# A change to a kernel

A Trainium2 kernel in raw Bass. Each change is traced through the code before it is run; then its result is given, and at the end why.

## The inputs

From the reference program:

~~~python
kernel_name = 'mk_hybrid_d1_jaxref_r8_04bc92'
~~~

The reference program's inputs, by name, type and shape:

~~~text
L0_attn_a_x: float32 [4, 1024, 128]
L0_attn_a_W_q: float32 [128, 64]
L0_attn_a_W_k: float32 [128, 64]
L0_attn_a_W_v: float32 [128, 64]
L0_attn_a_W_o: float32 [64, 128]
L0_attn_b_time_decay: float32 [128]
L0_attn_b_time_mix_k: float32 [128]
L0_attn_b_time_mix_v: float32 [128]
L0_attn_b_time_mix_r: float32 [128]
L0_attn_b_Wk: float32 [128, 128]
L0_attn_b_Wv: float32 [128, 128]
L0_attn_b_Wr: float32 [128, 128]
L0_attn_b_Wo: float32 [128, 128]
L0_ffn_router_W: float32 [128, 8]
L0_ffn_router_b: float32 [8]
L0_ffn_W1: float32 [8, 128, 512]
L0_ffn_b1: float32 [8, 512]
L0_ffn_W2: float32 [8, 512, 128]
L0_ffn_b2: float32 [8, 128]
~~~

## The kernel

This version passes the check below. Parts that the changes do not touch are left out, as marked.

~~~python
from contextlib import ExitStack
import concourse.bass as bass
from concourse import mybir
ALU = mybir.AluOpType
ACT = mybir.ActivationFunctionType
F32 = mybir.dt.float32
BF16 = mybir.dt.bfloat16
I32 = mybir.dt.int32
AX_X = mybir.AxisListType.X
P = 128
GT = 4
EPS = 1e-5
ROUND = 16582912.0
NB = 3
ND = 16
NW = 8
RW = 132
RSTD = P
NMR = P + 1
GATE = P + 2
IDC = P + 3
NOWHERE = 65536
NORM_BATCHES = [[0], [1], [2, 3], [4, 5], [6, 7]]
ROUTE_BATCHES = [[0], [1], [2], [3], [4], [5], [6, 7]]
STAGES = [(3, 9), (5, 8), (6, 22)]
CHOOSE_AT, COUNT_AT, TABLE_AT = 2, 4, 5
def after(eng, sem, n):
    if n > 0:
        eng.wait_ge(sem, n)
def batch_of(batches, g):
    return next(b for b, groups in enumerate(batches) if g in groups)
def batch_ending(batches, g):
    return next((b for b, groups in enumerate(batches) if groups[-1] == g), None)
def hybrid_block(nc, x, w_q, w_k, w_v, w_o, time_decay, mix_v, mix_r, rw_v, rw_r, rw_o,
                 router_w, router_b, w1b, w2, b2, out):
    B, T, D = x.shape
    H = w_q.shape[1]
    E, _, W1C = w1b.shape
    DF = w2.shape[1]
    assert D == P and 2 * H == P
    TOK = B * T
    NT = TOK // P
    NG = NT // GT
    assert T // P // GT == 2
    assert NORM_BATCHES[-1][-1] == ROUTE_BATCHES[-1][-1] == NG - 1
    C = DF // P
    ST = NT + E - 1
    GW = GT * P
    YC = P + 1 + E
    VC = H + E
    KC = VC + H
    LASTB = len(ROUTE_BATCHES) - 1
    LASTG = NG - 1
# ... lines 54 to 57 left out
    CAP = TOK + P
    SPARE = E - 1
    SR = E * CAP + SPARE * P
    x_tok = x.rearrange("b t d -> (b t) d")
    out_tok = out.rearrange("b t d -> (b t) d")
    sorted_rows = [nc.dram_tensor(f"sorted{l}", [SR, RW], F32).ap() for l in range(2)]
    x_mid = nc.dram_tensor("x_mid", [TOK, D], F32).ap()
    x_src = [x_tok, x_mid]
    x_new = [x_mid, out_tok]
    with ExitStack() as ctx:
        def sb(name, shape, dt=F32):
            return ctx.enter_context(nc.sbuf_tensor(name, shape, dt))
        def sem(name):
            return ctx.enter_context(nc.semaphore(name))
        def psum(name, shape):
            return ctx.enter_context(nc.psum_tensor(name, shape, F32))
# ... lines 74 to 83 left out
        before = sb("before", [P, P], BF16)
        ones_bf = sb("ones_bf", [P, P], BF16)
        ones_col = sb("ones_col", [P, 1])
        neg_half = sb("neg_half", [P, 2 * GT])
        unread = sb("unread", [P, 2 * GT])
        rev8 = sb("rev8", [P, E])
        cap8 = sb("cap8", [P, E])
        slot_p = sb("slot_p", [1, ST])
        wraw = sb("wraw", [P, 3 * H + E])
        wc = sb("wc", [P, 3 * H + E])
        wo_lo = sb("wo_lo", [H, D])
        woT = sb("woT", [P, H])
        wox = sb("wox", [P, YC])
        vec = sb("vec", [P, 3])
        mix_c = sb("mix_c", [P, 2])
        edec = sb("edec", [P, 1])
        decay = sb("decay", [P, 1])
        rwv = sb("rwv", [P, P])
        rwr = sb("rwr", [P, P])
        rwo = sb("rwo", [P, P])
        rwoT = sb("rwoT", [P, P])
        wx = sb("wx", [P, 2, P])
        wp = sb("wp", [P, 2, P])
        rtb = sb("rtb", [P, E])
        b2b = sb("b2b", [P, E, D])
        w2s = sb("w2s", [P, E, C, D])
        rows = sb("rows", [P, NT, RW])
        stats1 = sb("stats1", [P, NT, 6])
        stats2 = sb("stats2", [P, NT, 6])
        mv1 = sb("mv1", [P, NT, 2])
        mv2 = sb("mv2", [P, NT, 2])
        nmean1 = sb("nmean1", [P, NT])
        nmean2 = sb("nmean2", [P, NT])
        veps1 = sb("veps1", [P, NT])
        veps2 = sb("veps2", [P, NT])
        rstd1 = sb("rstd1", [P, NT])
        std1 = sb("std1", [P, NT])
        nmr1 = sb("nmr1", [P, NT])
        xn = [sb(f"xn{p}", [P, GT, D]) for p in range(2)]
        xnT = [sb(f"xnT{p}", [P, GW]) for p in range(2)]
        x2T = [sb(f"x2T{p}", [P, GW]) for p in range(2)]
        ex = sb("ex", [P, GW])
        rl = sb("rl", [P, GW])
        qk = [sb(f"qk{p}", [P, GW]) for p in range(2)]
        vT = [sb(f"vT{p}", [VC, GW]) for p in range(2)]
        kv = [sb(f"kv{p}", [P, GT, KC]) for p in range(2)]
        zT = [sb(f"zT{p}", [H, GW]) for p in range(2)]
        op = [sb(f"op{p}", [P, GW]) for p in range(2)]
        am = sb("am", [P, GT, P])
        state = [sb(f"state{p}", [H, GT, H]) for p in range(2)]
        dmax = sb("dmax", [P, NT])
        rden = sb("rden", [P, NT])
        sc = [sb(f"sc{p}", [P, 1 + GW]) for p in range(2)]
        sg = sb("sg", [P, GT, D])
        tm = sb("tm", [P, GT, D])
        lold = sb("lold", [P, NT, E])
        lnew = sb("lnew", [P, NT, E])
        lsum = sb("lsum", [P, NT, E])
        ls = sb("ls", [P, NT, E])
        lg = sb("lg", [P, NT, E])
        mx = sb("mx", [P, NT])
        ld = sb("ld", [P, NT, E])
        le = sb("le", [P, NT, E])
        sm = sb("sm", [P, NT])
        rv = sb("rv", [P, NT, E])
        top = sb("top", [P, NT])
        oh = sb("oh", [P, NT, E], BF16)
        posb = [sb(f"posb{b}", [P, GT * len(groups) + 1, E]) for b, groups in enumerate(ROUTE_BATCHES)]
        pick = sb("pick", [P, NT, E])
        place = sb("place", [P, NT], I32)
        tot = sb("tot", [1, len(STAGES), E])
        ntile = sb("ntile", [1, len(STAGES), 2, E])
        gone = sb("gone", [1, len(STAGES), E + 1])
        left = sb("left", [1, len(STAGES), E])
        cumt = sb("cumt", [1, len(STAGES), E])
        jump = sb("jump", [1, len(STAGES), 3, E])
        taken = sb("taken", [1, len(STAGES), 3, E])
        past = sb("past", [1, ST, E])
        prod = sb("prod", [1, ST, E])
# ... lines 163 to 167 left out
        pad16 = sb("pad16", [16, P // 16, RW])
        xs = [sb(f"xs{b}", [P, RW]) for b in range(ND)]
        xsn = [sb(f"xsn{b}", [P, D]) for b in range(NB)]
        xsT = [sb(f"xsT{b}", [P, P]) for b in range(NB)]
        w1s = [sb(f"w1s{b}", [P, W1C]) for b in range(NW)]
        hT = [sb(f"hT{b}", [P, C, P]) for b in range(NB)]
        ys = [sb(f"ys{b}", [P, D]) for b in range(ND)]
        s_const = sem("s_const")
# ... lines 176 to 188 left out
        BOTH = "st1 rs1 xn xT xTe st2 rs2 lead oh pos posb place xnew lgs".split()
        AS = {n: sem(f"a_{n}") for n in BOTH + ("qkp vp rel v phi z zq kvT kv scores am upd state o oe y "
                                                "dmax rden lold lnew").split()}
        BS = {n: sem(f"b_{n}") for n in BOTH + "scan mix sig vm x2T x2Te logits lnew".split()}
# ... lines 193 to 201 left out
        s_fill = [sem(f"s_fill{l}") for l in range(2)]
        s_sent = [[sem(f"s_sent{l}{s}") for s in range(len(STAGES))] for l in range(2)]
        s_xs = [sem(f"s_xs{b}") for b in range(ND)]
        s_w1 = [sem(f"s_w1_{b}") for b in range(NW)]
        s_sct = [sem(f"s_sct{b}") for b in range(ND)]
        s_xsn = sem("s_xsn")
        s_xsT = sem("s_xsT")
        s_xsTe = sem("s_xsTe")
# ... lines 210 to 216 left out
        def stage_of_batch(b):
            return next(s for s, (last, _) in enumerate(STAGES) if b <= last)
        def stage_slots(s):
            first = sum(n for _, n in STAGES[:s])
            return range(first, first + STAGES[s][1])
        def stage_of_slot(i):
            return next(s for s in range(len(STAGES)) if i in stage_slots(s))
        def rows_of_stage(s):
            return GT * sum(len(groups) for b, groups in enumerate(ROUTE_BATCHES) if stage_of_batch(b) == s)
        def tiles(g):
            return slice(g * GT, (g + 1) * GT)
        def span(groups):
            return slice(groups[0] * GT, (groups[-1] + 1) * GT)
        def val(t):
            return rows[:, t, 0:D]
        def column(c, t):
            return rows[:, t, c:c + 1].rearrange("p t o -> p (t o)")
        def per_tile(a, n):
            return a.unsqueeze(2).to_broadcast([P, n, E])
        def dmas(l, i, nbuf):
            return 16 * (l * len(range(i % nbuf, ST, nbuf)) + i // nbuf + 1)
        def ring_total(l, b, nbuf):
            return 16 * l * len(range(b, ST, nbuf))
        def in_16(a):
            return a.rearrange("(p r) w -> p r w", p=16)
        def fill_rows(eng, l, e):
            r = eng.value_load(ends[0:1, e:e + 1], min_val=0, max_val=E * CAP - P)
            eng.dma_start(in_16(sorted_rows[l][bass.ds(r, P), :]), pad16[:]).then_inc(s_fill[l], 16)
        block = ctx.enter_context(nc.Block())
        @block.sync
        def _(sp):
            def load_x(l, g):
                src = x_src[l].rearrange("(n p) d -> p n d", p=P)
                sp.dma_start(rows[:, tiles(g), 0:D], src[:, tiles(g), :]).then_inc(s_x_in[g], 16)
            def load_xs(l, i):
                after(sp, s_sct[i % ND], dmas(l, i, ND) - 16)
                r = sp.value_load(rtab[0:1, i:i + 1], min_val=0, max_val=SR - P)
                sp.dma_start(xs[i % ND][:], sorted_rows[l][bass.ds(r, P), :]).then_inc(s_xs[i % ND], 16)
            for l in range(2):
                load_x(l, 0)
# ... lines 257 to 265 left out
                if l == 0:
# ... lines 267 to 276 left out
                    for spare_of in range(2):
                        for n in range(SPARE):
                            sp.dma_start(in_16(sorted_rows[spare_of][E * CAP + n * P:E * CAP + (n + 1) * P, :]),
                                         pad16[:]).then_inc(s_spare, 16)
                for s in range(len(STAGES)):
                    if s == len(STAGES) - 1:
                        sp.wait_ge(s_ends[l], 1)
                        for e in range(E):
# ... lines 285 to 294 left out
        def _(pool):
            nc.gpsimd.memset(neg_half[:], -0.5)
            nc.gpsimd.memset(ident[:], 0.0)
            nc.gpsimd.memset(center[:], -1.0 / P)
            nc.gpsimd.memset(ones_col[:], 1.0).then_inc(s_memset, 1)
            pool.wait_ge(s_memset, 1)
            nc.gpsimd.affine_select(out=ident[:], in_=ident[:], compare_op=ALU.not_equal, fill=1.0, base=0,
                                    pattern=[[-1, P]], channel_multiplier=1)
            nc.gpsimd.affine_select(out=center[:], in_=center[:], compare_op=ALU.not_equal, fill=1.0 - 1.0 / P,
                                    base=0, pattern=[[-1, P]], channel_multiplier=1).then_inc(s_const, 1)
            def late_constants():
# ... lines 306 to 311 left out
                nc.gpsimd.memset(pad16[:, :, IDC:IDC + 1].bitcast(I32), NOWHERE).then_inc(s_pad, 1)
                pool.wait_ge(s_pad, 1)
                nc.gpsimd.affine_select(out=causal[:], in_=causal[:], compare_op=ALU.is_ge, fill=0.0, base=0,
                                        pattern=[[1, P]], channel_multiplier=-1)
                nc.gpsimd.affine_select(out=before[:], in_=before[:], compare_op=ALU.is_gt, fill=0.0, base=0,
                                        pattern=[[1, P]], channel_multiplier=-1)
                nc.gpsimd.iota(rev8[:], pattern=[[-1, E]], base=E, channel_multiplier=0,
                               allow_small_or_imprecise_dtypes=True)
                nc.gpsimd.iota(cap8[:], pattern=[[CAP, E]], base=0, channel_multiplier=0,
                               allow_small_or_imprecise_dtypes=True)
                for s, (_, slots) in enumerate(STAGES):
                    first = stage_slots(s)[0]
                    nc.gpsimd.iota(slot_p[:, first:first + slots], pattern=[[P, slots]], base=0,
                                   channel_multiplier=0, allow_small_or_imprecise_dtypes=True)
                nc.gpsimd.iota(column(IDC, slice(0, NT)).bitcast(I32), pattern=[[P, NT]], base=0,
                               channel_multiplier=1).then_inc(s_const, 1)
            def scales(S, b):
                groups = NORM_BATCHES[b]
                t = span(groups)
                n = GT * len(groups)
                pool.wait_ge(S["st1"], 2 * (groups[-1] + 1))
                if S is BS:
                    nc.gpsimd.tensor_scalar(nmean1[:, t], mv1[:, t, 0], -1.0, None, ALU.mult)
                nc.gpsimd.tensor_scalar(veps1[:, t], mv1[:, t, 1], EPS, None, ALU.add).then_inc(S["rs1"], 1)
                pool.wait_ge(S["rs1"], 3 * b + 1)
                nc.gpsimd.tensor_tensor(rstd1[:, t], veps1[:, t], neg_half[:, 0:n], ALU.pow).then_inc(S["rs1"], 1)
                pool.wait_ge(S["rs1"], 3 * b + 2)
                if S is AS:
                    nc.gpsimd.tensor_tensor(std1[:, t], veps1[:, t], rstd1[:, t], ALU.mult).then_inc(S["rs1"], 1)
                else:
                    nc.gpsimd.tensor_tensor(nmr1[:, t], nmean1[:, t], rstd1[:, t], ALU.mult).then_inc(S["rs1"], 1)
            def row_scales(S, b):
                groups = ROUTE_BATCHES[b]
                t = span(groups)
                n = GT * len(groups)
                pool.wait_ge(S["st2"], 2 * (groups[-1] + 1))
                nc.gpsimd.tensor_scalar(nmean2[:, t], mv2[:, t, 0], -1.0, None, ALU.mult)
                nc.gpsimd.tensor_scalar(veps2[:, t], mv2[:, t, 1], EPS, None, ALU.add).then_inc(S["rs2"], 1)
                pool.wait_ge(S["rs2"], 3 * b + 1)
                nc.gpsimd.tensor_tensor(column(RSTD, t), veps2[:, t], neg_half[:, 0:n], ALU.pow).then_inc(S["rs2"], 1)
                pool.wait_ge(S["rs2"], 3 * b + 2)
                nc.gpsimd.tensor_tensor(column(NMR, t), nmean2[:, t], column(RSTD, t), ALU.mult
                                        ).then_inc(S["rs2"], 1)
            def z_dot_q(g):
                p = g % 2
                pool.wait_ge(AS["z"], g + 1)
                pool.wait_ge(AS["phi"], g + 1)
                after(pool, AS["y"], g - 1)
                nc.gpsimd.tensor_tensor(op[p][0:H, :], zT[p][:], qk[p][0:H, :], ALU.mult).then_inc(AS["zq"], 1)
            def old_logits(g):
                pool.wait_ge(AS["kv"], g + 1)
                pool.wait_ge(AS["rs1"], 3 * (batch_of(NORM_BATCHES, g) + 1))
                nc.gpsimd.tensor_tensor(lold[:, tiles(g)], kv[g % 2][:, :, H:VC], per_tile(std1[:, tiles(g)], GT),
                                        ALU.mult).then_inc(AS["lold"], 1)
            def rows_ready(l, S, g):
                b = batch_of(ROUTE_BATCHES, g)
                pool.wait_ge(S["xnew"], g + 1)
                pool.wait_ge(S["rs2"], 3 * (b + 1))
                pool.wait_ge(s_gate[l], 2 * (b + 1))
                pool.wait_ge(S["place"], b + 1)
            def send_tile(l, t):
                b = batch_of(ROUTE_BATCHES, t // GT)
                pool.indirect_dma_start(sorted_rows[l], bass.IndirectOffsetOnAxis(ap=place[:, t:t + 1], axis=0),
                                        rows[:, t, :], None).then_inc(s_sent[l][stage_of_batch(b)], 16)
            def send(l, S, g, half=None):
                if half != 1:
                    rows_ready(l, S, g)
                for t in range(g * GT + (GT // 2 if half == 1 else 0), (g + 1) * GT - (GT // 2 if half == 0 else 0)):
                    send_tile(l, t)
            def scatter(l, i):
                b = i % ND
                pool.wait_ge(s_ys, l * ST + i + 1)
                pool.indirect_dma_start(x_new[l], bass.IndirectOffsetOnAxis(ap=xs[b][:, IDC:IDC + 1].bitcast(I32),
                                                                            axis=0),
                                        ys[b][:], None, bounds_check=TOK - 1, oob_is_err=False
                                        ).then_inc(s_sct[b], 16)
            def experts(l):
                for i in range(ST):
                    scatter(l, i)
                    if i == COUNT_AT - 1:
                        for g in ROUTE_BATCHES[LASTB]:
                            send(l, (AS, BS)[l], g)
            def first_indirect():
                pool.indirect_dma_start(x_new[0], bass.IndirectOffsetOnAxis(ap=pad[:, IDC:IDC + 1].bitcast(I32), axis=0),
                                        pad[:, 0:P], None, bounds_check=TOK - 1, oob_is_err=False
                                        ).then_inc(s_sent[0][0], 16)
            scales(AS, 0)
            late_constants()
            for b in range(1, len(NORM_BATCHES) - 1):
                scales(AS, b)
            first_indirect()
            for k in range(NG + 1):
                if k == 2:
                    scales(AS, len(NORM_BATCHES) - 1)
                if (b := batch_ending(ROUTE_BATCHES, k - 3)) is not None:
                    row_scales(AS, b)
                if 0 <= k - 1 < NG:
# ... lines 409 to 420 left out
            for k in range(NG + 1):
                if k == 1:
                    scales(BS, 3)
                    scales(BS, 4)
                if (b := batch_ending(ROUTE_BATCHES, k - 2)) is not None:
                    row_scales(BS, b)
                if k - 3 >= 0:
# ... lines 428 to 431 left out
        def _(act):
# ... lines 433 to 436 left out
            def fetch_table(function):
                act.wait_ge(s_memset, 1)
                nc.scalar.activation(unread[:], neg_half[:], function)
            def norm(S, g):
                p = g % 2
                b = batch_of(NORM_BATCHES, g)
                act.wait_ge(S["rs1"], 3 * b + (2 if S is AS else 3))
                after(act, S["xT"], g - 1)
                for j in range(GT):
                    t = g * GT + j
                    if S is AS:
                        last = nc.scalar.activation(xn[p][:, j], val(t), ACT.Copy, scale=rstd1[:, t:t + 1])
                    else:
                        last = nc.scalar.activation(xn[p][:, j], val(t), ACT.Identity, bias=nmr1[:, t:t + 1],
                                                    scale=rstd1[:, t:t + 1])
                last.then_inc(S["xn"], 1)
            def evac_xT(S, g, read):
                act.wait_ge(S["xT"], g + 1)
                after(act, S[read], g - 1)
                nc.scalar.copy(xnT[g % 2][:], bank[0][:]).then_inc(S["xTe"], 1)
            def lexp(l, S, b):
                t = span(ROUTE_BATCHES[b])
                act.wait_ge(S["lead"], b + 1)
                nc.scalar.activation(le[:, t], ld[:, t], ACT.Exp).then_inc(s_le[l], 1)
            def phi_parts(g):
                act.wait_ge(AS["qkp"], g + 1)
                after(act, AS["phi"], g)
                nc.scalar.activation(ex[:], bank[1][:], ACT.Exp)
                nc.scalar.activation(rl[:], bank[1][:], ACT.Relu).then_inc(AS["rel"], 1)
            def evac_v(g):
                act.wait_ge(AS["vp"], g + 1)
                after(act, AS["kvT"], g - 1)
                nc.scalar.copy(vT[g % 2][:], bank[2][0:VC, :]).then_inc(AS["v"], 1)
            def evac_kv(g):
                act.wait_ge(AS["kvT"], g + 1)
                after(act, AS["o"], g - 1)
                after(act, AS["lold"], g - 1)
                nc.scalar.copy(kv[g % 2][:, :, VC:KC], bank[1][:, 0:GT * H].rearrange("p (j c) -> p j c", j=GT))
                nc.scalar.copy(kv[g % 2][:, :, 0:VC], bank[3][:, 0:GT * VC].rearrange("p (j c) -> p j c", j=GT)
                               ).then_inc(AS["kv"], 1)
            def evac_o(g):
                act.wait_ge(AS["o"], g + 1)
                after(act, AS["y"], g - 1)
                nc.scalar.copy(op[g % 2][H:P, :], bank[5][H:P, :]).then_inc(AS["oe"], 1)
            def output_weights():
                act.wait_ge(s_wc_pe, 2)
                nc.scalar.copy(woT[:], bank[3][:, 0:H]).then_inc(s_wc_act, 1)
                act.wait_ge(s_wc_pe, 3)
                nc.scalar.copy(wox[H:P, D + 1:YC], bank[3][H:P, H:H + E]).then_inc(s_wc_act, 1)
            def load_w1(l, i):
                after(act, s_rA, l * ST + i - NW + 1)
                after(act, s_rD, l * ST + i - NW + 1)
                act.wait_ge(s_etab[l], 2 * (stage_of_slot(i) + 1))
                e = act.value_load(etab[0:1, i:i + 1], min_val=0, max_val=E - 1)
                act.dma_start(w1s[i % NW][:], w1b[bass.ds(e, 1)].rearrange("o d f -> (o d) f")
                              ).then_inc(s_w1[i % NW], 16)
            def attn_slot(k):
# ... lines 494 to 506 left out
                if 0 <= k - 1 < NG:
                    evac_o(k - 1)
                if (b := batch_ending(ROUTE_BATCHES, k - 3)) is not None and b < LASTB:
                    lexp(0, AS, b)
            def gates_of_mix(g):
                act.wait_ge(BS["mix"], g + 1)
                after(act, BS["vm"], g)
                src = mix_pair[g % 2][:].rearrange("t b (j w d) -> t b j w d", j=2, w=2)
                for i in range(2):
                    last = nc.scalar.activation(sg[:, 2 * i:2 * i + 2], src[:, i, :, 1], ACT.Tanh, scale=0.5)
                last.then_inc(BS["sig"], 1)
            def evac_x2T(g):
                act.wait_ge(BS["x2T"], g + 1)
                after(act, BS["logits"], g - 1)
                nc.scalar.copy(x2T[g % 2][:], bank[3][:]).then_inc(BS["x2Te"], 1)
            def mix_slot(k):
# ... lines 523 to 531 left out
                if 0 <= k - 1 < NG:
                    evac_x2T(k - 1)
                if (b := batch_ending(ROUTE_BATCHES, k - 2)) is not None and b < LASTB:
                    lexp(1, BS, b)
            def experts(l):
                def evac_xs(i):
                    act.wait_ge(s_xsT, l * ST + i + 1)
                    after(act, s_hD, l * ST + i - NB + 1)
                    nc.scalar.copy(xsT[i % NB][:], bank[i % 2][:, 0:P]).then_inc(s_xsTe, 1)
                def relu(i):
                    act.wait_ge(s_hA, l * ST + i + 1)
                    after(act, s_ye, l * ST + i - NB + 1)
                    for c in range(C // 2):
                        last = nc.scalar.activation(hT[i % NB][:, c], bank[2 + i % 2][:, c * P:(c + 1) * P], ACT.Relu,
                                                    bias=w1s[i % NW][:, DF + c:DF + c + 1])
                    last.then_inc(s_rA, 1)
# ... lines 548 to 558 left out
                        lexp(l, (AS, BS)[l], LASTB)
                    if i - 2 + NW < ST:
                        load_w1(l, i - 2 + NW)
            fetch_table(ACT.Exp)
            norm(AS, 0)
            act.wait_ge(s_wc_pe, 1)
            nc.scalar.copy(wc[:], bank[1][:, 0:3 * H + E]).then_inc(s_wc_act, 1)
            evac_xT(AS, 0, "vp")
            norm(AS, 1)
            for k in range(NG + 1):
                attn_slot(k)
                if k == 0:
                    output_weights()
                if k == 1:
                    act.wait_ge(s_wmix, 16 * 6)
                    nc.scalar.activation(edec[:], vec[:, 0:1], ACT.Exp).then_inc(s_decay, 1)
                    act.wait_ge(s_decay, 1)
                    nc.scalar.activation(decay[:], edec[:], ACT.Exp, scale=-1.0).then_inc(s_decay, 1)
            experts(0)
            norm(BS, 0)
            evac_xT(BS, 0, "mix")
            norm(BS, 1)
            for k in range(NG + 1):
                mix_slot(k)
            experts(1)
        @block.vector
        def _(dve):
            def moments(S, w, g):
                done = S[("st1", "st2")[w - 1]]
                stats = (stats1, stats2)[w - 1]
                mv = (mv1, mv2)[w - 1]
                for t in range(g * GT, (g + 1) * GT):
                    last = nc.vector.bn_stats(stats[:, t], val(t))
                last.then_inc(done, 1)
                dve.wait_ge(done, 2 * g + 1)
                for t in range(g * GT, (g + 1) * GT):
                    last = nc.vector.bn_aggr(mv[:, t], stats[:, t])
                last.then_inc(done, 1)
            def first_moments(l, g):
                dve.wait_ge(s_x_in[g], 16 * (l + 1))
                moments((AS, BS)[l], 1, g)
            def choose(l, S, b, half=None):
                t = span(ROUTE_BATCHES[b])
                n = GT * len(ROUTE_BATCHES[b])
                steps = 5 if l == 0 else 4
                done = [steps * b + (3 if l == 0 else 2) * (half == 1)]
                def step(ins):
                    done[0] += 1
                    ins.then_inc(s_route[l], 1)
                    dve.wait_ge(s_route[l], done[0])
                rev = rev8[:].unsqueeze(1).to_broadcast([P, n, E])
                if half != 1:
                    logits_of(l, S, b, t, n, step)
                if half != 0:
                    argmax_of(S, b, t, n, rev, step)
            def logits_of(l, S, b, t, n, step):
                dve.wait_ge(S["rs2"], 3 * b + 2)
                if l == 0:
                    dve.wait_ge(AS["lold"], ROUTE_BATCHES[b][-1] + 1)
                    step(nc.vector.tensor_tensor(lsum[:, t], lnew[:, t], lold[:, t], ALU.add))
                    sums = lsum[:, t]
                elif b == LASTB:
                    dve.wait_ge(S["lnew"], 1)
                    sums = lnew[:, t]
                else:
                    dve.wait_ge(S["logits"], ROUTE_BATCHES[b][-1] + 1)
                    sums = bank[6][:, 0:n * E].rearrange("p (j e) -> p j e", e=E)
                nc.vector.tensor_tensor(ls[:, t], sums, per_tile(column(RSTD, t), n), ALU.mult
                                        ).then_inc(S["lgs"], 1)
                dve.wait_ge(S["lgs"], b + 1)
                step(nc.vector.tensor_tensor(lg[:, t], ls[:, t], rtb[:].unsqueeze(1).to_broadcast([P, n, E]),
                                             ALU.add))
                step(nc.vector.tensor_reduce(mx[:, t], lg[:, t], AX_X, ALU.max))
            def argmax_of(S, b, t, n, rev, step):
                nc.vector.tensor_tensor(ld[:, t], lg[:, t], per_tile(mx[:, t], n), ALU.subtract
                                        ).then_inc(S["lead"], 1)
                dve.wait_ge(S["lead"], b + 1)
                step(nc.vector.scalar_tensor_tensor(out=rv[:, t], in0=ld[:, t], scalar=0.0, in1=rev,
                                                    op0=ALU.is_equal, op1=ALU.mult))
                step(nc.vector.tensor_reduce(top[:, t], rv[:, t], AX_X, ALU.max))
                nc.vector.tensor_tensor(oh[:, t], rev, per_tile(top[:, t], n), ALU.is_equal).then_inc(S["oh"], 1)
            def placed(l, S, b):
                t = span(ROUTE_BATCHES[b])
                n = GT * len(ROUTE_BATCHES[b])
                counts = bank[6][:, P:] if b == LASTB else (bank[2], bank[7])[l]
                dve.wait_ge(S["pos"], b + 1)
                so_far = cap8[:] if b == 0 else posb[b - 1][:, GT * len(ROUTE_BATCHES[b - 1])]
                nc.vector.tensor_tensor(posb[b][:], counts[:, 0:(n + 1) * E].rearrange("p (j e) -> p j e", e=E),
                                        so_far.unsqueeze(1).to_broadcast([P, n + 1, E]), ALU.add
                                        ).then_inc(S["posb"], 1)
                dve.wait_ge(S["posb"], 2 * b + 1)
                nc.vector.tensor_tensor(pick[:, t], posb[b][:, 0:n], oh[:, t], ALU.mult).then_inc(S["posb"], 1)
                dve.wait_ge(s_le[l], b + 1)
                nc.vector.tensor_reduce(sm[:, t], le[:, t], AX_X, ALU.add).then_inc(s_gate[l], 1)
                dve.wait_ge(S["posb"], 2 * b + 2)
                with nc.allow_low_precision(reason="whole numbers below 2**24"):
                    nc.vector.tensor_reduce(place[:, t], pick[:, t], AX_X, ALU.add).then_inc(S["place"], 1)
                dve.wait_ge(s_gate[l], 2 * b + 1)
                nc.vector.reciprocal(column(GATE, t), sm[:, t]).then_inc(s_gate[l], 1)
                if b == LASTB:
                    nc.vector.tensor_copy(ends[:], posb[b][0:1, n]).then_inc(s_ends[l], 1)
            outs = pair6[:, :, 0:2 * YC].rearrange("p b (j c) -> p b j c", c=YC)
            def by_bank(a):
                return a.rearrange("p (b j) -> p b j", b=2)
            def denominators(g):
                t = tiles(g)
                dve.wait_ge(AS["y"], g + 1)
                nc.vector.tensor_scalar(by_bank(dmax[:, t]), outs[:, :, :, D], 1e-6, None, ALU.max
                                        ).then_inc(AS["dmax"], 1)
                dve.wait_ge(AS["dmax"], g + 1)
                nc.vector.reciprocal(rden[:, t], dmax[:, t]).then_inc(AS["rden"], 1)
            def add_attention(g):
                t = tiles(g)
                dve.wait_ge(AS["rden"], g + 1)
                nc.vector.tensor_tensor(lnew[:, t].rearrange("p (b j) e -> p b j e", b=2), outs[:, :, :, D + 1:YC],
                                        by_bank(rden[:, t]).unsqueeze(3).to_broadcast([P, 2, 2, E]), ALU.mult
                                        ).then_inc(AS["lnew"], 1)
                for j in range(GT):
                    v = val(g * GT + j)
                    last = nc.vector.scalar_tensor_tensor(out=v, in0=outs[:, j // 2, j % 2, 0:D],
                                                          scalar=rden[:, g * GT + j:g * GT + j + 1], in1=v,
                                                          op0=ALU.mult, op1=ALU.add)
                last.then_inc(AS["xnew"], 1)
            def mask_scores(g):
                dve.wait_ge(AS["scores"], g + 1)
                after(dve, AS["o"], g)
                nc.vector.tensor_tensor(am[:], bank[4][:].rearrange("p (j t) -> p j t", j=GT),
                                        causal[:].unsqueeze(1).to_broadcast([P, GT, P]), ALU.mult).then_inc(AS["am"], 1)
            def add_state(g):
                n = GT if g % 2 == 0 else GT - 1
                dve.wait_ge(AS["upd"], g + 1)
                upd = bank[5][0:H, 0:H * n].rearrange("v (j k) -> v j k", j=n)
                if g % 2 == 0:
                    nc.vector.tensor_copy(state[0][:], upd).then_inc(AS["state"], 1)
                else:
                    dve.wait_ge(AS["state"], g)
                    nc.vector.tensor_tensor(state[1][:, 0:n], upd, state[0][:, GT - 1:GT].to_broadcast([H, n, H]),
                                            ALU.add).then_inc(AS["state"], 1)
            def phi(g):
                dve.wait_ge(AS["rel"], g + 1)
                after(dve, AS["o"], g - 1)
                after(dve, AS["zq"], g - 1)
                nc.vector.scalar_tensor_tensor(out=qk[g % 2][:], in0=ex[:], scalar=1.0, in1=rl[:],
                                               op0=ALU.min, op1=ALU.add).then_inc(AS["phi"], 1)
            def scan_z(g):
                p = g % 2
                dve.wait_ge(AS["phi"], g + 1)
                after(dve, AS["z"], g)
                nc.vector.tensor_tensor_scan(zT[p][:], ones_col[H:P, 0:1].to_broadcast([H, GW]), qk[p][H:P, :],
                                             0.0 if p == 0 else zT[0][:, GW - 1:GW], ALU.mult, ALU.add
                                             ).then_inc(AS["z"], 1)
            def attn_slot(k):
# ... lines 711 to 714 left out
                if 0 <= k - 1 < NG:
                    mask_scores(k - 1)
                if (b := batch_ending(ROUTE_BATCHES, k - 4)) is not None and b < LASTB - 1:
                    placed(0, AS, b)
                if 0 <= k - 2 < NG:
# ... lines 720 to 737 left out
            def scan_mix(g):
                p = g % 2
                dve.wait_ge(BS["xTe"], g + 1)
                after(dve, BS["mix"], g - 1)
                after(dve, BS["scan"], g)
                if p == 1:
                    nc.vector.tensor_copy(sc[1][:, 0:1], sc[0][:, GW:GW + 1])
                nc.vector.tensor_tensor_scan(sc[p][:, 1:1 + GW], decay[:, 0:1].to_broadcast([P, GW]), xnT[p][:],
                                             0.0 if p == 0 else sc[0][:, GW:GW + 1], ALU.mult, ALU.add
                                             ).then_inc(BS["scan"], 1)
            def add_mix(g):
                dve.wait_ge(BS["sig"], g + 1)
                after(dve, BS["xnew"], g)
                src = mix_pair[g % 2][:].rearrange("t b (j w d) -> t b j w d", j=2, w=2)
                for i in range(2):
                    last = nc.vector.scalar_tensor_tensor(out=tm[:, 2 * i:2 * i + 2], in0=sg[:, 2 * i:2 * i + 2],
                                                          scalar=1.0, in1=src[:, i, :, 0], op0=ALU.add, op1=ALU.mult)
                last.then_inc(BS["vm"], 1)
                dve.wait_ge(BS["vm"], g + 1)
                v = rows[:, tiles(g), 0:D]
                nc.vector.tensor_tensor(v, v, tm[:], ALU.add).then_inc(BS["xnew"], 1)
            def mix_slot(k):
                if 0 <= k - 1 < NG:
                    add_mix(k - 1)
                if k + 1 < NG:
                    scan_mix(k + 1)
                if (b := batch_ending(ROUTE_BATCHES, k - 3)) is not None and b < LASTB:
                    placed(1, BS, b)
                if (b := batch_ending(ROUTE_BATCHES, k - 2)) is not None and b < LASTB:
                    choose(1, BS, b)
                if 0 <= k - 1 < LASTG:
# ... lines 769 to 777 left out
            def keep_logits():
                t = span(ROUTE_BATCHES[LASTB])
                dve.wait_ge(BS["logits"], NG)
                nc.vector.tensor_copy(lnew[:, t], bank[6][:, 0:GT * len(ROUTE_BATCHES[LASTB]) * E].rearrange(
                    "p (j e) -> p j e", e=E)).then_inc(BS["lnew"], 1)
            def slot_table(l, s, parts=(0, 1, 2)):
                n = [sum(9 if i == 0 else 11 for i in range(s)) + (0, 5, 6 + (s > 0))[parts[0]]]
                final = s == len(STAGES) - 1
                b, count = STAGES[s]
                where = stage_slots(s)
                i = slice(where[0], where[0] + count)
                def step(ins):
                    n[0] += 1
                    ins.then_inc(s_table[l], 1)
                    dve.wait_ge(s_table[l], n[0])
                def per_slot(a):
                    return a.unsqueeze(1).to_broadcast([1, count, E])
                so_far = posb[b][0:1, GT * len(ROUTE_BATCHES[b])]
                jumps = jump[:, s, 2 if s > 0 else 0]
                if 0 in parts:
                    step(nc.vector.tensor_tensor(tot[:, s], so_far, cap8[0:1, :], ALU.subtract))
                    half = (P - 1) / 2 / P
                    step(nc.vector.tensor_scalar(ntile[:, s, 0], tot[:, s], 1.0 / P, half if final else -half,
                                                 ALU.mult, ALU.add))
                    step(nc.vector.tensor_scalar(ntile[:, s, 1], ntile[:, s, 0], ROUND, -ROUND, ALU.add, ALU.add))
                    step(nc.vector.scalar_tensor_tensor(out=left[:, s], in0=ntile[:, s, 1], scalar=float(P),
                                                        in1=gone[:, s, 0:E], op0=ALU.mult, op1=ALU.subtract))
                    step(nc.vector.tensor_tensor_scan(cumt[:, s], ones_col[0:1, 0:1].to_broadcast([1, E]), left[:, s], 0.0,
                                                      ALU.mult, ALU.add))
                if 1 in parts:
                    nc.vector.tensor_tensor(past[:, i], slot_p[:, i].unsqueeze(2).to_broadcast([1, count, E]),
                                            per_slot(cumt[:, s]), ALU.is_ge)
                    if s > 0:
                        nc.vector.tensor_tensor(jump[:, s, 1], gone[:, s, 1:E + 1], gone[:, s, 0:E], ALU.subtract)
                    step(nc.vector.tensor_scalar(jump[:, s, 0], left[:, s], -1.0, float(CAP), ALU.mult, ALU.add))
                    with nc.allow_low_precision(reason="whole numbers below 2**24"):
                        nc.vector.tensor_reduce(etab[:, i], past[:, i, 0:E - 1], AX_X, ALU.add).then_inc(s_etab[l], 1)
                    if s > 0:
                        step(nc.vector.tensor_tensor(jump[:, s, 2], jump[:, s, 0], jump[:, s, 1], ALU.add))
                if 2 in parts:
                    if not final:
                        nc.vector.tensor_tensor(taken[:, s, 0], left[:, s], cumt[:, s], ALU.subtract)
                    step(nc.vector.tensor_tensor(prod[:, i], past[:, i], per_slot(jumps), ALU.mult))
                    step(nc.vector.tensor_reduce(skip[:, i], prod[:, i], AX_X, ALU.add))
                    nc.vector.scalar_tensor_tensor(out=rtab[:, i], in0=skip[:, i], scalar=gone[:, s, 0:1],
                                                   in1=slot_p[:, i], op0=ALU.add, op1=ALU.add).then_inc(s_etab[l], 1)
                    if not final:
                        step(nc.vector.tensor_scalar(taken[:, s, 1], taken[:, s, 0], float(P * count), 0.0, ALU.add,
                                                     ALU.max))
                        if s == 0:
                            nc.vector.tensor_tensor(gone[:, 1, 0:E], taken[:, s, 1], left[:, s], ALU.min
                                                    ).then_inc(s_gone[l], 1)
                        else:
                            step(nc.vector.tensor_tensor(taken[:, s, 2], taken[:, s, 1], left[:, s], ALU.min))
                            nc.vector.tensor_tensor(gone[:, s + 1, 0:E], taken[:, s, 2], gone[:, s, 0:E], ALU.add
                                                    ).then_inc(s_gone[l], 1)
                        dve.wait_ge(s_gone[l], s + 1)
            def mix_weights(part):
                dve.wait_ge(s_setup_pe, part + 1)
                if part == 0:
                    nc.vector.tensor_copy(rwoT[:], bank[7][:, 0:P]).then_inc(s_setup_dve, 1)
                    nc.vector.tensor_scalar(mix_c[:], vec[:, 1:3], -1.0, 1.0, ALU.mult, ALU.add
                                            ).then_inc(s_setup_dve, 1)
                    return
                dve.wait_ge(s_setup_dve, 2)
                for w in range(2):
                    src = (bank[6][:, 0:P], bank[7][:, P:2 * P])[w]
                    share = (0.5, 1.0)[w]
                    nc.vector.tensor_scalar(wx[:, w], src, vec[:, 1 + w:2 + w], share, ALU.mult, ALU.mult)
                    last = nc.vector.tensor_scalar(wp[:, w], src, mix_c[:, w:w + 1], share, ALU.mult, ALU.mult)
                last.then_inc(s_setup_dve, 1)
            def experts(l):
                def norm_rows(i):
                    b = i % ND
                    dve.wait_ge(s_xs[b], dmas(l, i, ND))
                    after(dve, s_xsT, l * ST + i - NB + 1)
                    nc.vector.tensor_scalar(xsn[i % NB][:], xs[b][:, 0:D], xs[b][:, RSTD:RSTD + 1],
                                            xs[b][:, NMR:NMR + 1], ALU.mult, ALU.add).then_inc(s_xsn, 1)
                def hidden(i):
                    b = i % ND
                    e = dve.value_load(etab[0:1, i:i + 1], min_val=0, max_val=E - 1)
                    dve.wait_ge(s_xsn, l * ST + i + 1)
                    nc.vector.scalar_tensor_tensor(out=xs[b][:, 0:D],
                                                   in0=b2b[:, bass.ds(e, 1), :].rearrange("p o d -> p (o d)"),
                                                   scalar=xs[b][:, GATE:GATE + 1], in1=xs[b][:, 0:D],
                                                   op0=ALU.mult, op1=ALU.add).then_inc(s_pre, 1)
                    dve.wait_ge(s_hD, l * ST + i + 1)
                    after(dve, s_ye, l * ST + i - NB + 1)
                    for c in range(C // 2, C):
                        f = (c - C // 2) * P
                        last = nc.vector.tensor_scalar(hT[i % NB][:, c], bank[4 + i % 2][:, f:f + P],
                                                       w1s[i % NW][:, DF + c:DF + c + 1], 0.0, ALU.add,
                                                       ALU.max)
                    last.then_inc(s_rD, 1)
                def add_y(i):
                    b = i % ND
                    dve.wait_ge(s_ye, l * ST + i + 1)
                    dve.wait_ge(s_pre, l * ST + i + 1)
                    after(dve, s_sct[b], dmas(l, i, ND) - 16)
                    nc.vector.scalar_tensor_tensor(out=ys[b][:], in0=bank[6 + i % 2][:, 0:P],
                                                   scalar=xs[b][:, GATE:GATE + 1], in1=xs[b][:, 0:D],
                                                   op0=ALU.mult, op1=ALU.add).then_inc(s_ys, 1)
                S = (AS, BS)[l]
                final = len(STAGES) - 1
                dve.wait_ge(s_w2, 16 * (1 + E))
                for i in range(3):
                    norm_rows(i)
                if l == 0:
# ... lines 886 to 930 left out
        def _(pe):
            def weights():
                pe.wait_ge(s_const, 1)
                pe.wait_ge(s_wattn, 16 * 4)
                nc.tensor.matmul(bank[1][:, 0:3 * H + E], center[:], wraw[:], start=True, stop=True
                                 ).then_inc(s_wc_pe, 1)
            def output_weights():
                pe.wait_ge(s_wo, 16 * 2)
                nc.tensor.transpose(bank[3][:, 0:H], wo_lo[:], ident[0:H, 0:H]).then_inc(s_wc_pe, 1)
                pe.wait_ge(s_wc_act, 2)
                nc.tensor.matmul(bank[3][H:P, H:H + E], woT[:], wc[:, 3 * H:3 * H + E], start=True, stop=True
                                 ).then_inc(s_wc_pe, 1)
            def transpose_x(S, g):
                pe.wait_ge(S["xn"], g + 1)
                after(pe, S["xTe"], g)
                for j in range(GT):
                    last = nc.tensor.transpose(bank[0][:, j * P:(j + 1) * P], xn[g % 2][:, j], ident[:])
                last.then_inc(S["xT"], 1)
            def count(S, b, to):
                t = span(ROUTE_BATCHES[b])
                n = GT * len(ROUTE_BATCHES[b])
                pe.wait_ge(S["oh"], b + 1)
                after(pe, S["posb"], 2 * b - 1)
                nc.tensor.matmul(to[:, 0:n * E], before[:], oh[:, t].rearrange("p j e -> p (j e)"), start=True,
                                 stop=False, skip_group_check=True)
                for j in range(n):
                    o = oh[:, t.start + j:t.start + j + 1].to_broadcast([P, n - j, E])
                    last = nc.tensor.matmul(to[:, E * (j + 1):E * (n + 1)].rearrange("p (i e) -> p i e", e=E),
                                            ones_bf[:], o, start=False, stop=(j == n - 1), skip_group_check=True)
                last.then_inc(S["pos"], 1)
            def project_qk(g):
                pe.wait_ge(AS["xTe"], g + 1)
                if g == 0:
                    pe.wait_ge(s_wc_act, 1)
                after(pe, AS["rel"], g)
                after(pe, AS["kv"], g - 1)
                nc.tensor.matmul(bank[1][:], wc[:, 0:2 * H], xnT[g % 2][:], start=True, stop=True
                                 ).then_inc(AS["qkp"], 1)
            def project_v(g):
                after(pe, AS["v"], g)
                counted = [b for b, groups in enumerate(ROUTE_BATCHES) if groups[-1] + 4 <= g]
                after(pe, AS["posb"], 2 * len(counted) - 1)
                nc.tensor.matmul(bank[2][0:VC, :], wc[:, 2 * H:3 * H + E], xnT[g % 2][:], start=True, stop=True
                                 ).then_inc(AS["vp"], 1)
            def score(g):
                p = g % 2
                pe.wait_ge(AS["phi"], g + 1)
                pe.wait_ge(AS["v"], g + 1)
                after(pe, AS["am"], g)
                for j in range(GT):
                    t = slice(j * P, (j + 1) * P)
                    last = nc.tensor.matmul(bank[4][:, t], vT[p][0:H, t], qk[p][0:H, t], start=True, stop=True)
                last.then_inc(AS["scores"], 1)
# ... lines 984 to 996 left out
            def updates(g):
                p = g % 2
                n = GT if p == 0 else GT - 1
                pe.wait_ge(AS["kv"], g + 1)
                after(pe, AS["state"], g)
                for j in range(n):
                    last = nc.tensor.matmul(bank[5][0:H, H * j:H * n].rearrange("v (i k) -> v i k", k=H),
                                            kv[p][:, j, 0:H], kv[p][:, j:j + 1, VC:KC].to_broadcast([P, n - j, H]),
                                            start=(j == 0), stop=(j == n - 1))
                last.then_inc(AS["upd"], 1)
            def read_intra(g):
                p = g % 2
                pe.wait_ge(AS["am"], g + 1)
                after(pe, AS["oe"], g)
                for j in range(GT):
                    t = slice(j * P, (j + 1) * P)
                    nc.tensor.matmul(bank[5][H:P, t], kv[p][:, j, VC:KC], am[:, j], start=(j == 0), stop=False,
                                     skip_group_check=True)
            def read_inter(g):
                p = g % 2
                pe.wait_ge(AS["state"], g + 1)
                for j in range(GT):
                    if p == 0 and j == 0:
                        continue
                    t = slice(j * P, (j + 1) * P)
                    before_t = state[p][:, j - 1] if j > 0 else state[0][:, GT - 1]
                    last = nc.tensor.matmul(bank[5][H:P, t], before_t, qk[p][0:H, t], start=False,
                                            stop=(j == GT - 1), skip_group_check=True)
                last.then_inc(AS["o"], 1)
# ... lines 1026 to 1072 left out
            def transpose_x2(g):
                pe.wait_ge(BS["xnew"], g + 1)
                after(pe, BS["x2Te"], g)
                for j in range(GT):
                    last = nc.tensor.transpose(bank[3][:, j * P:(j + 1) * P], val(g * GT + j), ident[:])
                last.then_inc(BS["x2T"], 1)
            def logits(g):
                b = batch_of(ROUTE_BATCHES, g)
                first = (g - ROUTE_BATCHES[b][0]) * GT
                pe.wait_ge(BS["x2Te"], g + 1)
                after(pe, BS["lgs"], b)
                for j in range(GT):
                    last = nc.tensor.matmul(bank[6][:, E * (first + j):E * (first + j + 1)],
                                            x2T[g % 2][:, j * P:(j + 1) * P], wc[:, 3 * H:3 * H + E],
                                            start=True, stop=True)
                last.then_inc(BS["logits"], 1)
            def mix_slot(k):
                if k + 1 < NG:
                    transpose_x(BS, k + 1)
                if (b := batch_ending(ROUTE_BATCHES, k - 3)) is not None and b < LASTB:
                    count(BS, b, bank[7])
                if 0 <= k - 2 < NG:
                    logits(k - 2)
                if k < NG:
                    mix(k)
                if 0 <= k - 1 < LASTG:
                    transpose_x2(k - 1)
            def setup_transposes():
                pe.wait_ge(s_wmix, 16 * 6)
                nc.tensor.transpose(bank[7][:, 0:P], rwo[:], ident[:])
                nc.tensor.transpose(bank[7][:, P:2 * P], rwr[:], ident[:]).then_inc(s_setup_pe, 1)
            def setup_product():
                pe.wait_ge(s_setup_dve, 1)
                nc.tensor.matmul(bank[6][:, 0:P], rwv[:], rwoT[:], start=True, stop=True).then_inc(s_setup_pe, 1)
            def experts(l):
                S = (AS, BS)[l]
                def turn(i):
                    pe.wait_ge(s_xsn, l * ST + i + 1)
                    after(pe, s_xsTe, l * ST + i - 1)
                    nc.tensor.transpose(bank[i % 2][:, 0:P], xsn[i % NB][:], ident[:]).then_inc(s_xsT, 1)
                def first(i):
                    pe.wait_ge(s_xsTe, l * ST + i + 1)
                    pe.wait_ge(s_w1[i % NW], dmas(l, i, NW))
                    for half, ready, used in ((0, s_hA, s_rA), (1, s_hD, s_rD)):
                        after(pe, used, l * ST + i - 1)
                        for c in range(C // 2):
                            f = (half * (C // 2) + c) * P
                            mm = nc.tensor.matmul(bank[2 + 2 * half + i % 2][:, c * P:(c + 1) * P],
                                                  w1s[i % NW][:, f:f + P], xsT[i % NB][:], start=True, stop=True)
                        mm.then_inc(ready, 1)
# ... lines 1123 to 1158 left out
            def keep_clock(n):
                for _ in range(n):
                    nc.tensor.matmul(bank[0][:], ident[:], w2s[:, 0].rearrange("f c d -> f (c d)"), start=True, stop=True)
# ... lines 1162 to 1183 left out
_INS = ['L0_attn_a_x', 'L0_attn_a_W_q', 'L0_attn_a_W_k', 'L0_attn_a_W_v', 'L0_attn_a_W_o',
# ... lines 1185 to 1187 left out
def kernel(**inputs):
# ... lines 1189 to 1197 left out
    for name in _INS:
        a = _np.ascontiguousarray(inputs[name])
        arrays[f"in_{name}"] = a
        args.append(nc.dram_tensor(f"in_{name}", a.shape, _mybir.dt.from_np(a.dtype), kind="ExternalInput").ap())
    out = nc.dram_tensor("out", inputs['L0_attn_a_x'].shape, _mybir.dt.float32, kind="ExternalOutput").ap()
# ... lines 1203 to 1206 left out
~~~

## The check

Each version is built for the chip and then run in the instruction-level simulator with its race detector on. The run must end, and the outputs must be finite and agree with the reference within bounds. A version can fail by a data race, a semaphore race, a deadlock, NaN or inf, wrong values, a read of memory that it has not written, or a refusal by the build. The simulator fills memory that was never written with NaN and refuses most reads of bytes that still belong to an earlier tile. The race detector takes semaphore waits and drains, with what follows from them, as order. Queue order serves between TensorE's matmuls and transposes, except in the row-tile case below; on another engine it does not order a compute instruction's write after an earlier compute instruction's read, whatever the distance. It also counts as data races, when nothing orders them, two engines on one PSUM bank and 32-partition quadrant, reads included; two matmuls from different row tiles of one tiling mode into one bank and quadrant; and two Pool instructions in which different Q7 cores both read or both write the same 16 partitions, the cores being counted from each operand's start partition. A wait on an engine's compute instruction covers its earlier compute instructions. Most reads of SBUF or PSUM bytes last written under another tensor's name are refused, padding included.

## Change 1, to the kernel above

~~~diff
--- before.py
+++ after.py
@@ -16,7 +16,7 @@
 NW = 8
 RW = 132
 RSTD = P
-NMR = P + 1
+MEAN = P + 1
 GATE = P + 2
 IDC = P + 3
 NOWHERE = 65536
@@ -111,11 +111,8 @@
         stats1 = sb("stats1", [P, NT, 6])
         stats2 = sb("stats2", [P, NT, 6])
         mv1 = sb("mv1", [P, NT, 2])
-        mv2 = sb("mv2", [P, NT, 2])
         nmean1 = sb("nmean1", [P, NT])
-        nmean2 = sb("nmean2", [P, NT])
         veps1 = sb("veps1", [P, NT])
-        veps2 = sb("veps2", [P, NT])
         rstd1 = sb("rstd1", [P, NT])
         std1 = sb("std1", [P, NT])
         nmr1 = sb("nmr1", [P, NT])
@@ -343,14 +340,8 @@
             def row_scales(S, b):
                 groups = ROUTE_BATCHES[b]
                 t = span(groups)
-                n = GT * len(groups)
                 pool.wait_ge(S["st2"], 2 * (groups[-1] + 1))
-                nc.gpsimd.tensor_scalar(nmean2[:, t], mv2[:, t, 0], -1.0, None, ALU.mult)
-                nc.gpsimd.tensor_scalar(veps2[:, t], mv2[:, t, 1], EPS, None, ALU.add).then_inc(S["rs2"], 1)
-                pool.wait_ge(S["rs2"], 3 * b + 1)
-                nc.gpsimd.tensor_tensor(column(RSTD, t), veps2[:, t], neg_half[:, 0:n], ALU.pow).then_inc(S["rs2"], 1)
-                pool.wait_ge(S["rs2"], 3 * b + 2)
-                nc.gpsimd.tensor_tensor(column(NMR, t), nmean2[:, t], column(RSTD, t), ALU.mult
+                nc.gpsimd.tensor_scalar(column(RSTD, t), column(GATE, t), EPS, -0.5, ALU.add, ALU.pow
                                         ).then_inc(S["rs2"], 1)
             def z_dot_q(g):
                 p = g % 2
@@ -366,7 +357,7 @@
             def rows_ready(l, S, g):
                 b = batch_of(ROUTE_BATCHES, g)
                 pool.wait_ge(S["xnew"], g + 1)
-                pool.wait_ge(S["rs2"], 3 * (b + 1))
+                pool.wait_ge(S["rs2"], b + 1)
                 pool.wait_ge(s_gate[l], 2 * (b + 1))
                 pool.wait_ge(S["place"], b + 1)
             def send_tile(l, t):
@@ -586,13 +577,13 @@
             def moments(S, w, g):
                 done = S[("st1", "st2")[w - 1]]
                 stats = (stats1, stats2)[w - 1]
-                mv = (mv1, mv2)[w - 1]
                 for t in range(g * GT, (g + 1) * GT):
                     last = nc.vector.bn_stats(stats[:, t], val(t))
                 last.then_inc(done, 1)
                 dve.wait_ge(done, 2 * g + 1)
                 for t in range(g * GT, (g + 1) * GT):
-                    last = nc.vector.bn_aggr(mv[:, t], stats[:, t])
+                    to = mv1[:, t] if w == 1 else rows[:, t, MEAN:MEAN + 2]
+                    last = nc.vector.bn_aggr(to, stats[:, t])
                 last.then_inc(done, 1)
             def first_moments(l, g):
                 dve.wait_ge(s_x_in[g], 16 * (l + 1))
@@ -612,7 +603,7 @@
                 if half != 0:
                     argmax_of(S, b, t, n, rev, step)
             def logits_of(l, S, b, t, n, step):
-                dve.wait_ge(S["rs2"], 3 * b + 2)
+                dve.wait_ge(S["rs2"], b + 1)
                 if l == 0:
                     dve.wait_ge(AS["lold"], ROUTE_BATCHES[b][-1] + 1)
                     step(nc.vector.tensor_tensor(lsum[:, t], lnew[:, t], lold[:, t], ALU.add))
@@ -851,8 +842,8 @@
                     b = i % ND
                     dve.wait_ge(s_xs[b], dmas(l, i, ND))
                     after(dve, s_xsT, l * ST + i - NB + 1)
-                    nc.vector.tensor_scalar(xsn[i % NB][:], xs[b][:, 0:D], xs[b][:, RSTD:RSTD + 1],
-                                            xs[b][:, NMR:NMR + 1], ALU.mult, ALU.add).then_inc(s_xsn, 1)
+                    nc.vector.tensor_scalar(xsn[i % NB][:], xs[b][:, 0:D], xs[b][:, MEAN:MEAN + 1],
+                                            xs[b][:, RSTD:RSTD + 1], ALU.subtract, ALU.mult).then_inc(s_xsn, 1)
                 def hidden(i):
                     b = i % ND
                     e = dve.value_load(etab[0:1, i:i + 1], min_val=0, max_val=E - 1)
~~~

### Trace

**Step 1. The hunks in order.**
- Hunk 1 renames column 129 of a row from `NMR` to `MEAN`. `RSTD` = 128, `GATE` = 130, `IDC` = 131 and `RW` = 132 stay.
- Hunk 2 drops the SBUF tensors `mv2`, `nmean2` and `veps2`.
- Hunk 3 reduces `row_scales` on Pool from four instructions to one. It reads `column(GATE, t)`, writes `column(RSTD, t)` and adds 1 to `rs2` instead of 3. Two self-waits go.
- Hunk 4 changes the `rs2` threshold in `rows_ready` from `3 * (b + 1)` to `b + 1`.
- Hunk 5 makes second-norm `bn_aggr` on VectorE write `rows[:, t, 129:131]`.
- Hunk 6 changes the `rs2` threshold in `logits_of` from `3 * b + 2` to `b + 1`.
- Hunk 7 makes `norm_rows` subtract `MEAN` and then multiply by `RSTD`.

**Step 2. Layout of the new row.** `mv2[:, t, 0]` was used as the mean and `mv2[:, t, 1]` as the variance. With `MEAN:MEAN + 2` = 129:131, the mean lands in column 129 and the variance in column 130, which is `GATE`. The output is [128, 2] fp32 with unit step, the shape that `mv1[:, t]` still has. Column 131 with the token ids is not touched. `val(t)` covers 0:128, so neither the `bn_stats` reads nor the PE transposes of `val` overlap the new bytes.

**Step 3. The Pool instruction.** `tensor_scalar(column(RSTD, t), column(GATE, t), EPS, -0.5, ALU.add, ALU.pow)` computes (var + 1e-5)^-0.5, which is what `veps2` followed by `pow` with `neg_half` gave. Both operands are fp32 in SBUF with step 132 elements along the partition, and both start at partition 0. For a one-group batch the count is 4, for [6, 7] it is 8, and input and output agree. The old code already wrote `column(RSTD, t)` and `column(NMR, t)` on this engine with this stride. Is `pow` as the second operation legal there? `pow` ran on Pool through `tensor_tensor`, and two-operation `tensor_scalar` is printed on VectorE. The Trainium skill does not say anything against `pow` in the second place. This stays a small risk, not a fault.

**Step 4. The removed self-waits.** The waits at `3 * b + 1` and `3 * b + 2` protected `veps2` and `RSTD` between Pool instructions. With one instruction there is no intermediate. Each Q7 core reads and writes its own 16 partitions, and the output column differs from the input column. Nothing is left for those waits to guard.

**Step 5. The `rs2` counts.** Batch 0 brings `rs2` to 1, batch 1 to 2, batch 3 to 4 and batch 6 to 7.
- `logits_of` for b = 0 waits for 1, for b = 3 waits for 4, and for b = 6 waits for 7.
- `rows_ready` waits for the same values.

`AS` and `BS` hold separate semaphores, so layer 1 starts again from 0. All increments come from Pool in batch order, and a wait on one covers the earlier ones. The old threshold `3 * b + 2` in `logits_of` meant "RSTD written", and `b + 1` now means exactly that. The printed Pool loops call `row_scales` at the same places, before any printed use, so no new cycle appears there. Any `rs2` wait in the omitted parts cannot be seen.

**Step 6. Read of the variance against `bn_aggr`.** `row_scales` begins with `pool.wait_ge(S["st2"], 2 * (groups[-1] + 1))`. `moments` adds 2 per group, the second increment being on the last `bn_aggr`. For group 0 the wait is 2, for group 3 it is 8, and for batch [6, 7] it is 16. Each value is reached only by that last increment, which covers the three earlier `bn_aggr` instructions. The variance is written before it is read, under the name `rows`.

**Step 7. Can the gate overwrite the variance too early?** `placed` runs `nc.vector.reciprocal(column(GATE, t), sm[:, t])` on VectorE into the bytes that Pool reads. This write after read across engines needs a semaphore. `placed` first waits `pos >= b + 1`. `count` raises `pos` after waiting `oh >= b + 1`, and `oh` is raised by `argmax_of`, which uses `lg` from `logits_of`. `logits_of` opens with `dve.wait_ge(S["rs2"], b + 1)` on the same VectorE queue. So when the reciprocal issues, VectorE has already waited for the Pool instruction that reads the variance. The split by `half` in `choose` does not change that, because half 1 needs half 0's `lg`. The same wait also orders `bn_aggr`'s write before the reciprocal's write, through `st2` and `rs2`. In the old code the `rs2` wait was about `RSTD` alone. Now it carries the gate column as well, and the placement suffices.

**Step 8. What is sent.** `send_tile` reads all 132 columns. `rows_ready` waits for `xnew`, `rs2 >= b + 1`, `s_gate >= 2 * (b + 1)` and `place`.
- `MEAN` is covered because Pool waited on `st2` in `row_scales`.
- `RSTD` is covered by `rs2`.
- `GATE` is covered because `2 * (b + 1)` is reached by the reciprocal's increment; the `sm` reduction gives only `2 * b + 1`.

So the gate column holds the gate and not the variance when it leaves. The threshold matters more now, and it is exact.

**Step 9. Layer 1 over layer 0.** In layer 1 `bn_aggr` writes columns 129 and 130 while layer 0's send DMAs might still read them. Formerly Pool wrote column 129 and VectorE wrote 130 only in `placed`, later than `moments`. `moments(BS, 2, g)` follows the layer-1 mix on VectorE, which follows `first_moments(1, g)` with `s_x_in[g] >= 32`. That count needs `load_x(1, g)` to finish, and that load writes `rows[:, tiles(g), 0:D]`, the same rows that the sends read, from the `x_mid` that the layer-0 scatters produce. VectorE has in any case waited `s_xs` for every layer-0 slot in `norm_rows`, and those loads read `sorted_rows`, which the sends fill. The SP waits on `s_sent` are in left-out lines. What is printed shows the new writes behind the existing reload of the same rows, so no earlier access is exposed.

**Step 10. `norm_rows`.** The old form was x·rstd + (−mean·rstd). The new one is (x − mean)·rstd, with `ALU.subtract` taking in0 minus the scalar. Both pointer scalars are [128, 1] fp32, and the VectorE page asks that the two share a dtype, which they do. Both lie in the same tile, at partition 0 like the input. Filler rows come from `pad16`, whose fill apart from `IDC` is in left-out lines. Columns 128 and 129 were read by the old formula as well, and a row of finite values stays finite. `hidden` and `add_y` still read column 130 as the gate from `xs`.

**Step 11. Removed names.** `mv2`, `nmean2`, `veps2` and `NMR` have no remaining printed use. `n` in `row_scales` goes with its only reader. `neg_half` still serves `scales` and `fetch_table`. SBUF use shrinks.

**Step 12. Weighing.** No place leads to a failure. The riskiest new access is the variance parked in `GATE`, which the reciprocal later overwrites. It is closed by `dve.wait_ge(S["rs2"], b + 1)` in `logits_of`, which lies before `placed` through `oh` and `pos`. What remains is the legality of add-then-`pow` on Pool and the unseen lines. The forecast is a pass.

Verdict before the run: it passes the check (chance of passing: 90 in 100).

### Result

The version was refused by the build.

~~~text
AssertionError: tensor_scalar on nc.gpsimd: op0=add and op1=pow must each be one of bypass, add, subtract, mult, max, min, is_equal, is_gt, is_ge, is_le, is_lt, the Pool engine's TENSOR_SCALAR op set (neuron-cc: NCC_IXCG966 "Instruction engine check failed (Pool)"; a bit-vector op pair is a Vector-engine-only form there, NCC_IBIR766). not_equal and the bit-vector ops run on nc.vector.tensor_scalar; divide, pow, mod and abs_max on neither engine's tensor_scalar
  line 1194, in kernel: hybrid_block(nc, *args, out)
  line 291, in hybrid_block: @block.gpsimd
  line 398, in _: row_scales(AS, b)
  line 344, in row_scales: nc.gpsimd.tensor_scalar(column(RSTD, t), column(GATE, t), EPS, -0.5, ALU.add, ALU.pow
~~~

## Trying a fix

The message refuses op0=add with op1=pow in `tensor_scalar` on `nc.gpsimd`; `pow` is outside that instruction's set. The instruction is the single one that hunk 3 left in `row_scales`, reached from `row_scales(AS, b)`. Step 3 called this only a small risk. The old code added with `tensor_scalar` and used `pow` only in `tensor_tensor` against `neg_half`, as `scales` still does. VectorE's `tensor_scalar` has no `pow` either, so moving the line would not help. A repair must split the work on Pool, restore `n`, and put a wait between the halves. `column(RSTD, t)` can hold variance plus `EPS`, so `veps2` stays gone. Each batch then adds 2 to `rs2`, and both consumers must wait for `2 * (b + 1)`. No other printed Pool `tensor_scalar` uses `pow`.

~~~diff
--- before.py
+++ after.py
@@ -341,6 +341,10 @@
                 groups = ROUTE_BATCHES[b]
                 t = span(groups)
+                n = GT * len(groups)
                 pool.wait_ge(S["st2"], 2 * (groups[-1] + 1))
-                nc.gpsimd.tensor_scalar(column(RSTD, t), column(GATE, t), EPS, -0.5, ALU.add, ALU.pow
+                nc.gpsimd.tensor_scalar(column(RSTD, t), column(GATE, t), EPS, None, ALU.add
+                                        ).then_inc(S["rs2"], 1)
+                pool.wait_ge(S["rs2"], 2 * b + 1)
+                nc.gpsimd.tensor_tensor(column(RSTD, t), column(RSTD, t), neg_half[:, 0:n], ALU.pow
                                         ).then_inc(S["rs2"], 1)
             def z_dot_q(g):
@@ -358,5 +362,5 @@
                 b = batch_of(ROUTE_BATCHES, g)
                 pool.wait_ge(S["xnew"], g + 1)
-                pool.wait_ge(S["rs2"], b + 1)
+                pool.wait_ge(S["rs2"], 2 * (b + 1))
                 pool.wait_ge(s_gate[l], 2 * (b + 1))
                 pool.wait_ge(S["place"], b + 1)
@@ -604,5 +608,5 @@
                     argmax_of(S, b, t, n, rev, step)
             def logits_of(l, S, b, t, n, step):
-                dve.wait_ge(S["rs2"], b + 1)
+                dve.wait_ge(S["rs2"], 2 * (b + 1))
                 if l == 0:
                     dve.wait_ge(AS["lold"], ROUTE_BATCHES[b][-1] + 1)
~~~

Both Pool instructions now have forms that the kernel already used. The wait at `2 * b + 1` orders the intermediate before `pow`, and `2 * (b + 1)` keeps `logits_of` and the sends off it; the reciprocal still follows the variance's read. In-place `pow` is elementwise, with equal start partitions. No SBUF tensor is added. The remaining risks are an `rs2` wait in left-out lines, and a fault in the packed `bn_aggr` output that the refusal hid. A pass is likely. Chance of passing: 90 in 100.

The patched version passed the check.

The run confirms that the fused instruction was the fault and that nothing behind it fails the check; the patched version was not run on a chip. The patch cures the fault for the check. It gives up the single-instruction `row_scales` and brings back one self-wait, while the three tensors stay removed. "A repair must split the work on Pool" is too strong: a `Sqrt` ACTIVATE and VectorE's reciprocal could supply the value.

## Why change 1 failed

The deciding rule comes from the message: each operation of a Pool `tensor_scalar` must belong to that instruction's own set. The set of another form on the same engine does not count. Before the change, `row_scales` gave the add of `EPS` to `tensor_scalar` and left the power to `tensor_tensor`, with a wait between the two.

On a chip. The build refuses this version, so no program exists and nothing reaches a chip.

The trace in hindsight. Step 3 went wrong. It asked "Is `pow` as the second operation legal there?" and closed with "This stays a small risk, not a fault", resting on `pow` in Pool's `tensor_tensor` and on two-operation `tensor_scalar` on VectorE. Neither shows that Pool's `tensor_scalar` takes `pow`. The printed code held a hint: a [128, 8] tensor `neg_half` is filled with -0.5, and both `scales` and `row_scales` spend a separate instruction, a semaphore step and a wait on the power, although a `tensor_scalar` with `EPS` stood just before it. That suggests the fused form was unavailable.

Step 12 then named the parked variance as the riskiest access and left the legality of the operation as a remainder; its sentence "No place leads to a failure" was false. The recounts of `rs2` and `st2` in steps 5 and 6 and the ordering in step 7 hold. The patched version keeps the variance in the gate column with the same ordering, with the `rs2` thresholds doubled.

To carry over. When a change moves an ALU operation into another instruction form, such as `pow` from Pool's `tensor_tensor` into `tensor_scalar`, check that form's own set of operations on that engine. An operation working in one form on the engine is no evidence for the other.
